# First full kernel for the three-layer pairwise-interaction tower: embedding gather, five-engine pipeline with counted semaphores, split-precision matmuls and top MLP

A Trainium2 kernel in raw Bass, reviewed for correctness before it was run.

## The reference

~~~python
import numpy as np
import jax
import jax.numpy as jnp
def _softmax(x, axis=-1):
    return jax.nn.softmax(x, axis=axis)
def _gelu(x):
    return jax.nn.gelu(x, approximate=True)
def _silu(x):
    return jax.nn.silu(x)
def _sigmoid(x):
    return jax.nn.sigmoid(x)
def _layernorm(x, axis=-1, eps=1e-05):
    m = jnp.mean(x, axis=axis, keepdims=True)
    v = jnp.var(x, axis=axis, keepdims=True)
    return (x - m) / jnp.sqrt(v + eps)
def _scatter_add(tgt, idx, src, axis=0):
    return tgt.at[idx].add(src)
def _segment_sum(src, seg, n):
    return jax.ops.segment_sum(src, seg, n)
kernel_name = 'mk_dlrm_tower_d1_rec_r8_c2f529'
def setup_inputs(seed: int=0):
    np.random.seed(seed)
    _w = jnp.asarray
    def _rec_inputs():
        import jax
        import jax.numpy as jnp
        _tk = jax.random.key(seed)
        dense_ctx = jax.random.normal(jax.random.fold_in(_tk, 190), (512, 16), jnp.float32)
        ids = jnp.stack([jax.random.randint(jax.random.fold_in(_tk, 200 + f), (512,), 0, v, jnp.int32) for f, v in enumerate([12500, 12500, 12500, 1000, 1250, 1000, 125000, 1000, 12500, 12500, 125000, 1000, 125000, 12500, 125000, 12500, 12500, 125000, 1250, 1250, 12500, 125000, 1000, 1000, 1250, 1250, 12500, 1250, 1000, 1250, 1250, 1000, 12500, 12500, 12500, 1000, 1250, 1000, 12500])], axis=1)
        tbl_0 = 0.05 * jax.random.normal(jax.random.fold_in(_tk, 500 + 0), (12500, 32), jnp.float32)
        tbl_1 = 0.05 * jax.random.normal(jax.random.fold_in(_tk, 500 + 1), (12500, 32), jnp.float32)
        tbl_2 = 0.05 * jax.random.normal(jax.random.fold_in(_tk, 500 + 2), (12500, 32), jnp.float32)
        tbl_3 = 0.05 * jax.random.normal(jax.random.fold_in(_tk, 500 + 3), (1000, 32), jnp.float32)
        tbl_4 = 0.05 * jax.random.normal(jax.random.fold_in(_tk, 500 + 4), (1250, 32), jnp.float32)
        tbl_5 = 0.05 * jax.random.normal(jax.random.fold_in(_tk, 500 + 5), (1000, 32), jnp.float32)
        tbl_6 = 0.05 * jax.random.normal(jax.random.fold_in(_tk, 500 + 6), (125000, 32), jnp.float32)
        tbl_7 = 0.05 * jax.random.normal(jax.random.fold_in(_tk, 500 + 7), (1000, 32), jnp.float32)
        tbl_8 = 0.05 * jax.random.normal(jax.random.fold_in(_tk, 500 + 8), (12500, 32), jnp.float32)
        tbl_9 = 0.05 * jax.random.normal(jax.random.fold_in(_tk, 500 + 9), (12500, 32), jnp.float32)
        tbl_10 = 0.05 * jax.random.normal(jax.random.fold_in(_tk, 500 + 10), (125000, 32), jnp.float32)
        tbl_11 = 0.05 * jax.random.normal(jax.random.fold_in(_tk, 500 + 11), (1000, 32), jnp.float32)
        tbl_12 = 0.05 * jax.random.normal(jax.random.fold_in(_tk, 500 + 12), (125000, 32), jnp.float32)
        tbl_13 = 0.05 * jax.random.normal(jax.random.fold_in(_tk, 500 + 13), (12500, 32), jnp.float32)
        tbl_14 = 0.05 * jax.random.normal(jax.random.fold_in(_tk, 500 + 14), (125000, 32), jnp.float32)
        tbl_15 = 0.05 * jax.random.normal(jax.random.fold_in(_tk, 500 + 15), (12500, 32), jnp.float32)
        tbl_16 = 0.05 * jax.random.normal(jax.random.fold_in(_tk, 500 + 16), (12500, 32), jnp.float32)
        tbl_17 = 0.05 * jax.random.normal(jax.random.fold_in(_tk, 500 + 17), (125000, 32), jnp.float32)
        tbl_18 = 0.05 * jax.random.normal(jax.random.fold_in(_tk, 500 + 18), (1250, 32), jnp.float32)
        tbl_19 = 0.05 * jax.random.normal(jax.random.fold_in(_tk, 500 + 19), (1250, 32), jnp.float32)
        tbl_20 = 0.05 * jax.random.normal(jax.random.fold_in(_tk, 500 + 20), (12500, 32), jnp.float32)
        tbl_21 = 0.05 * jax.random.normal(jax.random.fold_in(_tk, 500 + 21), (125000, 32), jnp.float32)
        tbl_22 = 0.05 * jax.random.normal(jax.random.fold_in(_tk, 500 + 22), (1000, 32), jnp.float32)
        tbl_23 = 0.05 * jax.random.normal(jax.random.fold_in(_tk, 500 + 23), (1000, 32), jnp.float32)
        tbl_24 = 0.05 * jax.random.normal(jax.random.fold_in(_tk, 500 + 24), (1250, 32), jnp.float32)
        tbl_25 = 0.05 * jax.random.normal(jax.random.fold_in(_tk, 500 + 25), (1250, 32), jnp.float32)
        tbl_26 = 0.05 * jax.random.normal(jax.random.fold_in(_tk, 500 + 26), (12500, 32), jnp.float32)
        tbl_27 = 0.05 * jax.random.normal(jax.random.fold_in(_tk, 500 + 27), (1250, 32), jnp.float32)
        tbl_28 = 0.05 * jax.random.normal(jax.random.fold_in(_tk, 500 + 28), (1000, 32), jnp.float32)
        tbl_29 = 0.05 * jax.random.normal(jax.random.fold_in(_tk, 500 + 29), (1250, 32), jnp.float32)
        tbl_30 = 0.05 * jax.random.normal(jax.random.fold_in(_tk, 500 + 30), (1250, 32), jnp.float32)
        tbl_31 = 0.05 * jax.random.normal(jax.random.fold_in(_tk, 500 + 31), (1000, 32), jnp.float32)
        tbl_32 = 0.05 * jax.random.normal(jax.random.fold_in(_tk, 500 + 32), (12500, 32), jnp.float32)
        tbl_33 = 0.05 * jax.random.normal(jax.random.fold_in(_tk, 500 + 33), (12500, 32), jnp.float32)
        tbl_34 = 0.05 * jax.random.normal(jax.random.fold_in(_tk, 500 + 34), (12500, 32), jnp.float32)
        tbl_35 = 0.05 * jax.random.normal(jax.random.fold_in(_tk, 500 + 35), (1000, 32), jnp.float32)
        tbl_36 = 0.05 * jax.random.normal(jax.random.fold_in(_tk, 500 + 36), (1250, 32), jnp.float32)
        tbl_37 = 0.05 * jax.random.normal(jax.random.fold_in(_tk, 500 + 37), (1000, 32), jnp.float32)
        tbl_38 = 0.05 * jax.random.normal(jax.random.fold_in(_tk, 500 + 38), (12500, 32), jnp.float32)
        _rk = jax.random.fold_in(_tk, 7)
        W_top1 = 0.049029 * jax.random.normal(jax.random.fold_in(_tk, 801), (416, 512), jnp.float32)
        W_top2 = 0.0441942 * jax.random.normal(jax.random.fold_in(_tk, 802), (512, 256), jnp.float32)
        W_top3 = 0.0625 * jax.random.normal(jax.random.fold_in(_tk, 803), (256, 1), jnp.float32)
        b_top1 = jnp.zeros((512,), jnp.float32)
        b_top2 = jnp.zeros((256,), jnp.float32)
        return (dense_ctx, ids, tbl_0, tbl_1, tbl_2, tbl_3, tbl_4, tbl_5, tbl_6, tbl_7, tbl_8, tbl_9, tbl_10, tbl_11, tbl_12, tbl_13, tbl_14, tbl_15, tbl_16, tbl_17, tbl_18, tbl_19, tbl_20, tbl_21, tbl_22, tbl_23, tbl_24, tbl_25, tbl_26, tbl_27, tbl_28, tbl_29, tbl_30, tbl_31, tbl_32, tbl_33, tbl_34, tbl_35, tbl_36, tbl_37, tbl_38, W_top1, b_top1, W_top2, b_top2, W_top3)
    dense_ctx, ids, tbl_0, tbl_1, tbl_2, tbl_3, tbl_4, tbl_5, tbl_6, tbl_7, tbl_8, tbl_9, tbl_10, tbl_11, tbl_12, tbl_13, tbl_14, tbl_15, tbl_16, tbl_17, tbl_18, tbl_19, tbl_20, tbl_21, tbl_22, tbl_23, tbl_24, tbl_25, tbl_26, tbl_27, tbl_28, tbl_29, tbl_30, tbl_31, tbl_32, tbl_33, tbl_34, tbl_35, tbl_36, tbl_37, tbl_38, W_top1, b_top1, W_top2, b_top2, W_top3 = _rec_inputs()
    def _L0_rec_setup():
        import jax, jax.numpy as jnp
        import numpy as np
        LAYER_SIZE = [200, 200, 200]
        SPLIT_HALF = True
        key = jax.random.key(seed)
        ks = jax.random.split(key, 8)
        B, F0, D = (256, 39, 32)
        field_nums = [F0]
        for i, s in enumerate(LAYER_SIZE):
            field_nums.append(s // 2 if SPLIT_HALF and i != len(LAYER_SIZE) - 1 else s)
        inp = {'x': jax.random.normal(ks[0], (B, F0, D), dtype=jnp.float32)}
        for i, s in enumerate(LAYER_SIZE):
            fan_in = field_nums[i] * F0
            scale = float(np.sqrt(6.0 / (fan_in + s)))
            inp[f'W{i}'] = jax.random.uniform(ks[1 + i], (fan_in, s), dtype=jnp.float32, minval=-scale, maxval=scale)
            inp[f'b{i}'] = jnp.zeros((s,), dtype=jnp.float32)
        return inp
    _L0_rec_all = _L0_rec_setup()
    _L0_rec_in = {k: v for k, v in _L0_rec_all.items() if k in ('W0', 'W1', 'W2', 'b0', 'b1', 'b2')}
    del _L0_rec_all
    return {'dense_ctx': dense_ctx, 'ids': ids, 'tbl_0': tbl_0, 'tbl_1': tbl_1, 'tbl_2': tbl_2, 'tbl_3': tbl_3, 'tbl_4': tbl_4, 'tbl_5': tbl_5, 'tbl_6': tbl_6, 'tbl_7': tbl_7, 'tbl_8': tbl_8, 'tbl_9': tbl_9, 'tbl_10': tbl_10, 'tbl_11': tbl_11, 'tbl_12': tbl_12, 'tbl_13': tbl_13, 'tbl_14': tbl_14, 'tbl_15': tbl_15, 'tbl_16': tbl_16, 'tbl_17': tbl_17, 'tbl_18': tbl_18, 'tbl_19': tbl_19, 'tbl_20': tbl_20, 'tbl_21': tbl_21, 'tbl_22': tbl_22, 'tbl_23': tbl_23, 'tbl_24': tbl_24, 'tbl_25': tbl_25, 'tbl_26': tbl_26, 'tbl_27': tbl_27, 'tbl_28': tbl_28, 'tbl_29': tbl_29, 'tbl_30': tbl_30, 'tbl_31': tbl_31, 'tbl_32': tbl_32, 'tbl_33': tbl_33, 'tbl_34': tbl_34, 'tbl_35': tbl_35, 'tbl_36': tbl_36, 'tbl_37': tbl_37, 'tbl_38': tbl_38, 'W_top1': W_top1, 'b_top1': b_top1, 'W_top2': W_top2, 'b_top2': b_top2, 'W_top3': W_top3, 'L0_rec_W0': _L0_rec_in['W0'], 'L0_rec_W1': _L0_rec_in['W1'], 'L0_rec_W2': _L0_rec_in['W2'], 'L0_rec_b0': _L0_rec_in['b0'], 'L0_rec_b1': _L0_rec_in['b1'], 'L0_rec_b2': _L0_rec_in['b2']}
def reference(dense_ctx, ids, tbl_0, tbl_1, tbl_2, tbl_3, tbl_4, tbl_5, tbl_6, tbl_7, tbl_8, tbl_9, tbl_10, tbl_11, tbl_12, tbl_13, tbl_14, tbl_15, tbl_16, tbl_17, tbl_18, tbl_19, tbl_20, tbl_21, tbl_22, tbl_23, tbl_24, tbl_25, tbl_26, tbl_27, tbl_28, tbl_29, tbl_30, tbl_31, tbl_32, tbl_33, tbl_34, tbl_35, tbl_36, tbl_37, tbl_38, W_top1, b_top1, W_top2, b_top2, W_top3, L0_rec_W0, L0_rec_W1, L0_rec_W2, L0_rec_b0, L0_rec_b1, L0_rec_b2):
    import jax
    import jax.numpy as jnp
    def _L0_rec_ref(x, W0, W1, W2, b0, b1, b2):
        import jax, jax.numpy as jnp
        import numpy as np
        LAYER_SIZE = [200, 200, 200]
        SPLIT_HALF = True
        Ws = [W0, W1, W2]
        bs = [b0, b1, b2]
        B, F0, D = x.shape
        hidden = x
        finals = []
        n_layers = len(LAYER_SIZE)
        for i in range(n_layers):
            z = jnp.einsum('bmd,bnd->bmnd', x, hidden).reshape(B, -1, D)
            cur = jnp.einsum('bcd,co->bod', z, Ws[i]) + bs[i][None, :, None]
            cur = jax.nn.relu(cur)
            if SPLIT_HALF and i != n_layers - 1:
                half = LAYER_SIZE[i] // 2
                hidden, direct = (cur[:, :half, :], cur[:, half:, :])
            else:
                direct = cur
                hidden = cur
            finals.append(direct)
        result = jnp.concatenate(finals, axis=1)
        return jnp.sum(result, axis=-1)
    e = jnp.stack([tbl_0[ids[:, 0]], tbl_1[ids[:, 1]], tbl_2[ids[:, 2]], tbl_3[ids[:, 3]], tbl_4[ids[:, 4]], tbl_5[ids[:, 5]], tbl_6[ids[:, 6]], tbl_7[ids[:, 7]], tbl_8[ids[:, 8]], tbl_9[ids[:, 9]], tbl_10[ids[:, 10]], tbl_11[ids[:, 11]], tbl_12[ids[:, 12]], tbl_13[ids[:, 13]], tbl_14[ids[:, 14]], tbl_15[ids[:, 15]], tbl_16[ids[:, 16]], tbl_17[ids[:, 17]], tbl_18[ids[:, 18]], tbl_19[ids[:, 19]], tbl_20[ids[:, 20]], tbl_21[ids[:, 21]], tbl_22[ids[:, 22]], tbl_23[ids[:, 23]], tbl_24[ids[:, 24]], tbl_25[ids[:, 25]], tbl_26[ids[:, 26]], tbl_27[ids[:, 27]], tbl_28[ids[:, 28]], tbl_29[ids[:, 29]], tbl_30[ids[:, 30]], tbl_31[ids[:, 31]], tbl_32[ids[:, 32]], tbl_33[ids[:, 33]], tbl_34[ids[:, 34]], tbl_35[ids[:, 35]], tbl_36[ids[:, 36]], tbl_37[ids[:, 37]], tbl_38[ids[:, 38]]], axis=1)
    z = _L0_rec_ref(e, L0_rec_W0, L0_rec_W1, L0_rec_W2, L0_rec_b0, L0_rec_b1, L0_rec_b2)
    z = z.reshape(z.shape[0], -1)
    h = jnp.concatenate([z, dense_ctx], axis=1)
    h = jnp.maximum(h @ W_top1 + b_top1, 0.0)
    h = jnp.maximum(h @ W_top2 + b_top2, 0.0)
    y = h @ W_top3
    return y
_drawn_inputs = setup_inputs
def setup_inputs(seed=0):
    import zlib
    import numpy as np
    out = dict(_drawn_inputs(seed))
    spreads = {'b_top1': (0.0, 2.0),
     'b_top2': (0.0, 2.0),
     'L0_rec_b0': (0.0, 0.612),
     'L0_rec_b1': (0.0, 0.8),
     'L0_rec_b2': (0.0, 2.0)}
    factors = {'tbl_0': 8.0,
     'tbl_1': 8.0,
     'tbl_2': 8.0,
     'tbl_3': 8.0,
     'tbl_4': 8.0,
     'tbl_5': 8.0,
     'tbl_6': 8.0,
     'tbl_7': 8.0,
     'tbl_8': 8.0,
     'tbl_9': 8.0,
     'tbl_10': 8.0,
     'tbl_11': 8.0,
     'tbl_12': 8.0,
     'tbl_13': 8.0,
     'tbl_14': 8.0,
     'tbl_15': 8.0,
     'tbl_16': 8.0,
     'tbl_17': 8.0,
     'tbl_18': 8.0,
     'tbl_19': 8.0,
     'tbl_20': 8.0,
     'tbl_21': 8.0,
     'tbl_22': 8.0,
     'tbl_23': 8.0,
     'tbl_24': 8.0,
     'tbl_25': 8.0,
     'tbl_26': 8.0,
     'tbl_27': 8.0,
     'tbl_28': 8.0,
     'tbl_29': 8.0,
     'tbl_30': 8.0,
     'tbl_31': 8.0,
     'tbl_32': 8.0,
     'tbl_33': 8.0,
     'tbl_34': 8.0,
     'tbl_35': 8.0,
     'tbl_36': 8.0,
     'tbl_37': 8.0,
     'tbl_38': 8.0,
     'L0_rec_W0': 8.0,
     'L0_rec_W1': 7.239,
     'L0_rec_W2': 4.642,
     'dense_ctx': 32.074}
    for name, (base, spread) in spreads.items():
        noise = np.random.default_rng([zlib.crc32(name.encode()), seed]).standard_normal(out[name].shape)
        drawn = base * np.exp(spread * noise) if base else spread * noise
        out[name] = jnp.asarray(drawn.astype(out[name].dtype))
    for name, factor in factors.items():
        out[name] = (out[name] * factor).astype(out[name].dtype)
    return out
~~~

## The kernel

A first version; none has passed the check yet.

The kernel gathers 39 embedding rows per sample into a DRAM scratch, then walks 32 chunks of 16 samples through three interaction layers. VectorE forms the products in PSUM. ScalarE and VectorE split them into high and low float32r parts, and TensorE contracts them with weights split the same way. Layer 0 of the next chunk runs between layers 1 and 2 of the current one so that the reload of hidden rows is hidden. The per-chunk sums collect in `mixed`, and a three-layer MLP then produces the output from SBUF that the main phase no longer uses.

~~~python
from contextlib import ExitStack
import concourse.bass as bass
from concourse import mybir
F32 = mybir.dt.float32
F32R = mybir.dt.float32r
I32 = mybir.dt.int32
U32 = mybir.dt.uint32
ALU = mybir.AluOpType
ACT = mybir.ActivationFunctionType
AX = mybir.AxisListType
BATCH, FIELDS, DIM = 512, 39, 32
HIDDEN, MIX = 100, 200
CONTEXT, TOP1, TOP2 = 16, 512, 256
P = 128
GROUPS, FIELD_TILES = 5, 8
LANES, HIDDEN_TILES = 25, 4
ROWS = GROUPS * LANES
CHUNK_BATCH = 16
CHUNK = CHUNK_BATCH * DIM
CHUNKS = BATCH // CHUNK_BATCH
CHUNKS_PER_GATHER = P // CHUNK_BATCH
UNIT = 2
UNITS_OF_LAYER = [FIELD_TILES // UNIT, FIELD_TILES * HIDDEN_TILES // UNIT, FIELD_TILES * HIDDEN_TILES // UNIT]
UNITS_PER_STEP = sum(UNITS_OF_LAYER)
PASSES_PER_STEP = 3
PRODUCT_SLOTS = 2
SPLIT_SLOTS = 3
assert UNITS_PER_STEP % PRODUCT_SLOTS == 0 and UNITS_PER_STEP % SPLIT_SLOTS == 0
def pair_runs():
    runs = []
    for g in range(GROUPS):
        for lane in range(3 * FIELD_TILES):
            field = FIELD_TILES * ((g + lane // FIELD_TILES) % GROUPS) + lane % FIELD_TILES
            p = g * LANES + lane
            if field >= FIELDS:
                continue
            if runs and runs[-1][0] + runs[-1][2] == p and runs[-1][1] + runs[-1][2] == field:
                runs[-1][2] += 1
            else:
                runs.append([p, field, 1])
    return runs
PAIR_RUNS = pair_runs()
class Pass:
    def __init__(self, layer, ahead, first_unit, index):
        self.layer = layer
        self.ahead = ahead
        self.first_unit = first_unit
        self.index = index
        self.units = UNITS_OF_LAYER[layer]
OPENING = Pass(0, 0, 0, 0)
def passes_of_step(last):
    first = [Pass(1, 0, UNITS_OF_LAYER[0], 1)]
    if not last:
        first.append(Pass(0, 1, first[-1].first_unit + first[-1].units, 2))
    return first + [Pass(2, 0, first[-1].first_unit + first[-1].units, first[-1].index + 1)]
def following(p, last):
    if p is None:
        return None, False
    ps = passes_of_step(last)
    at = [q.index for q in ps].index(p.index)
    if at + 1 < len(ps):
        return ps[at + 1], False
    return (None, False) if last else (Pass(1, 1, UNITS_OF_LAYER[0] + UNITS_PER_STEP, 1 + PASSES_PER_STEP), True)
def tower(nc, dense_t, ids, tables, w0, w0_mirror, w1, w2, cin_bias, w_top1, b_top1, w_top2, b_top2, w_top3, out):
    with ExitStack() as whole:
        def sb(stack, name, shape, dt=F32):
            return stack.enter_context(nc.sbuf_tensor(name, shape, dt))
        def sem(name):
            return whole.enter_context(nc.semaphore(name))
        x_rows = nc.dram_tensor("x_rows", (CHUNKS, FIELDS, CHUNK), F32, kind="Internal").ap()
        w_hi, w_lo = [], []
        for layer, tiles in enumerate([(1,), (HIDDEN_TILES,), (HIDDEN_TILES,)]):
            w_hi.append(sb(whole, f"w{layer}_hi", [P, tiles[0], FIELD_TILES, MIX], F32R))
            w_lo.append(sb(whole, f"w{layer}_lo", [P, tiles[0], FIELD_TILES, MIX], F32R))
        mixed = sb(whole, "mixed", [P, 4, BATCH])
        sums = sb(whole, "sums", [P, 4, CHUNK_BATCH])
        bias = sb(whole, "bias", [P, 3, 2])
        bias_top1 = sb(whole, "bias_top1", [P, TOP1 // P])
        bias_top2 = sb(whole, "bias_top2", [P, TOP2 // P])
        y_row = sb(whole, "y_row", [P, BATCH])
        gather_ids = sb(whole, "gather_ids", [P, FIELDS], I32)
        gathered = sb(whole, "gathered", [P, FIELDS, DIM])
        with ExitStack() as opening:
            raw0 = sb(opening, "raw0", [P, 1, FIELD_TILES, MIX])
            raw0m = sb(opening, "raw0m", [P, 1, FIELD_TILES, MIX])
            raw1 = sb(opening, "raw1", [P, HIDDEN_TILES, FIELD_TILES, MIX])
            raw2 = sb(opening, "raw2", [P, HIDDEN_TILES, FIELD_TILES, MIX])
        raw = [raw0, raw1, raw2]
        with ExitStack() as main:
            fields = [sb(main, f"fields{n}", [P, FIELD_TILES, CHUNK]) for n in range(2)]
            pair = sb(main, "pair", [P, CHUNK])
            hidden = [None] + [sb(main, f"hidden{n}", [P, HIDDEN_TILES, CHUNK]) for n in (1, 2)]
            activated = [sb(main, f"activated{n}", [P, CHUNK]) for n in (0, 1)]
            z_hi = [sb(main, f"z_hi{n}", [P, UNIT, CHUNK], F32R) for n in range(SPLIT_SLOTS)]
            z_lo = [sb(main, f"z_lo{n}", [P, UNIT, CHUNK], F32R) for n in range(SPLIT_SLOTS)]
        closing = whole.enter_context(ExitStack())
        top1 = sb(closing, "top1", [P, 4, TOP1])
        top1_context = sb(closing, "top1_context", [P, TOP1])
        context = sb(closing, "context", [P, BATCH])
        top2 = sb(closing, "top2", [P, TOP1 // P, TOP2])
        top3 = sb(closing, "top3", [P, TOP2 // P])
        t1 = sb(closing, "t1", [P, TOP1 // P, BATCH])
        t2 = sb(closing, "t2", [P, TOP2 // P, BATCH])
        z = [whole.enter_context(nc.psum_tensor(f"z{n}", [P, UNIT, CHUNK], F32)) for n in range(PRODUCT_SLOTS)]
        mix = [whole.enter_context(nc.psum_tensor(f"mix{n}", [P, 2, CHUNK], F32)) for n in range(2)]
        raw_loaded = [sem(f"raw_loaded{n}") for n in range(4)]
        small_loaded = sem("small_loaded")
        w0_folded = sem("w0_folded")
        w_hi_made = sem("w_hi_made")
        w_lo_made = sem("w_lo_made")
        padding_zero = sem("padding_zero")
        ids_loaded = sem("ids_loaded")
        rows_gathered = sem("rows_gathered")
        rows_stored = sem("rows_stored")
        chunks_stored = sem("chunks_stored")
        fields_loaded = [sem(f"fields_loaded{n}") for n in range(2)]
        pair_loaded = sem("pair_loaded")
        hidden_loaded = [None] + [[sem(f"hidden{n}_loaded{j}") for j in range(HIDDEN_TILES)] for n in (1, 2)]
        products_made = sem("products_made")
        hi_made = sem("hi_made")
        lo_made = sem("lo_made")
        units_mixed = sem("units_mixed")
        passes_activated = sem("passes_activated")
        hidden_activated = [sem(f"hidden_activated{n}") for n in (0, 1)]
        passes_summed = sem("passes_summed")
        sums_stored = [sem(f"sums_stored{n}") for n in range(3)]
        top_loaded = sem("top_loaded")
        t1_mixed, t1_made = sem("t1_mixed"), sem("t1_made")
        t2_mixed, t2_made = sem("t2_mixed"), sem("t2_made")
        y_mixed, y_made, y_stored = sem("y_mixed"), sem("y_made"), sem("y_stored")
        waits_passed = {"sp": sem("sp_waits_passed"), "pool": sem("pool_waits_passed")}
        block = whole.enter_context(nc.Block())
        def wait_alone(engine, name, semaphore, count):
            engine.wait_ge(semaphore, count)
            engine.sem_inc(waits_passed[name], 1)
        def over_steps(engine, step):
            step(0, 0, True, False)
            with engine.Fori(1, CHUNKS - 2, 2) as c:
                step(c, 1, False, False)
                step(c + 1, 0, False, False)
            step(CHUNKS - 1, 1, False, True)
        def direct_halves(layer):
            return [(0, 2), (1, 3)] if layer == 2 else [(1, layer)]
        @block.sync
        def _(sp):
            for n, (tile, source) in enumerate([(raw0, w0), (raw0m, w0_mirror), (raw1, w1), (raw2, w2)]):
                sp.dma_start(tile[0:ROWS], source).then_inc(raw_loaded[n], 16)
            sp.dma_start(bias[0:HIDDEN], cin_bias).then_inc(small_loaded, 16)
            sp.dma_start(bias_top1[:], b_top1).then_inc(small_loaded, 16)
            sp.dma_start(bias_top2[:], b_top2).then_inc(small_loaded, 16)
            def load_fields(c, parity):
                wait_alone(sp, "sp", chunks_stored, c + 1)
                for g in range(GROUPS):
                    n = min(FIELD_TILES, FIELDS - FIELD_TILES * g)
                    rows = x_rows[bass.ds(c, 1), FIELD_TILES * g:FIELD_TILES * g + n, :]
                    sp.dma_start(fields[parity][LANES * g:LANES * (g + 1), 0:n, :],
                                 rows.to_broadcast([LANES, n, CHUNK])).then_inc(fields_loaded[parity], 16)
                for p, f, n in PAIR_RUNS:
                    sp.dma_start(pair[p:p + n, :],
                                 x_rows[bass.ds(c, 1), f:f + n, :].rearrange("c f s -> (c f) s")).then_inc(pair_loaded, 16)
            def spread_hidden(layer, c):
                wait_alone(sp, "sp", hidden_activated[layer - 1], c + 1)
                for j in range(HIDDEN_TILES):
                    for g in range(GROUPS):
                        sp.dma_start(hidden[layer][LANES * g:LANES * (g + 1), j, :],
                                     activated[layer - 1][LANES * j:LANES * (j + 1), :]
                                     ).then_inc(hidden_loaded[layer][j], 16)
            def store_sums(layer, c, passes):
                wait_alone(sp, "sp", passes_summed, passes)
                k, n = direct_halves(layer)[0][1], len(direct_halves(layer))
                sp.dma_start(mixed[0:HIDDEN, k:k + n, bass.ds(c * CHUNK_BATCH, CHUNK_BATCH)],
                             sums[0:HIDDEN, k:k + n, :]).then_inc(sums_stored[layer], 16)
            sp.wait_ge(padding_zero, 3)
            load_fields(0, 0)
            spread_hidden(1, 0)
            def step(c, parity, first, last):
                if first:
                    store_sums(0, 0, 1)
                if not last:
                    if not first:
                        wait_alone(sp, "sp", products_made, c * UNITS_PER_STEP + UNITS_OF_LAYER[0])
                    load_fields(c + 1, 1 - parity)
                if not first:
                    store_sums(2, c - 1, c * PASSES_PER_STEP + 1)
                spread_hidden(2, c)
                store_sums(1, c, c * PASSES_PER_STEP + 2)
                if not last:
                    spread_hidden(1, c + 1)
                    store_sums(0, c + 1, c * PASSES_PER_STEP + 3)
            over_steps(sp, step)
            store_sums(2, CHUNKS - 1, CHUNKS * PASSES_PER_STEP)
            sp.wait_ge(y_made, 1)
            sp.dma_start(out, y_row[0:1, :]).then_inc(y_stored, 16)
            sp.wait_ge(y_stored, 16)
        @block.gpsimd
        def _(pool):
            with pool.Fori(0, BATCH // P) as part:
                pool.dma_start(gather_ids[:], ids[bass.ds(part * P, P), :]).then_inc(ids_loaded, 16)
                wait_alone(pool, "pool", ids_loaded, part * 16 + 16)
                for f in range(FIELDS):
                    pool.indirect_dma_start(
                        out=gathered[:, f, :], out_offset=None, in_=tables[f],
                        in_offset=bass.IndirectOffsetOnAxis(ap=gather_ids[:, f:f + 1].bitcast(U32), axis=0),
                    ).then_inc(rows_gathered, 16)
                wait_alone(pool, "pool", rows_gathered, part * (16 * FIELDS) + 16 * FIELDS)
                for k in range(CHUNKS_PER_GATHER):
                    pool.dma_start(
                        x_rows[bass.ds(part * CHUNKS_PER_GATHER + k, 1), :, :].rearrange(
                            "c f (b d) -> b (c f) d", d=DIM),
                        gathered[k * CHUNK_BATCH:(k + 1) * CHUNK_BATCH, :, :]).then_inc(rows_stored, 16)
                wait_alone(pool, "pool", rows_stored, part * (16 * CHUNKS_PER_GATHER) + 16 * CHUNKS_PER_GATHER)
                pool.sem_inc(chunks_stored, CHUNKS_PER_GATHER)
        @block.scalar
        def _(act):
            for layer in range(3):
                if layer == 0:
                    act.wait_ge(w0_folded, 1)
                else:
                    act.wait_ge(raw_loaded[layer + 1], 16)
                for j in range(1 if layer == 0 else HIDDEN_TILES):
                    act.activation(w_hi[layer][0:ROWS, j], raw[layer][0:ROWS, j], ACT.Copy).then_inc(w_hi_made, 1)
            act.wait_ge(small_loaded, 48)
            def make_hi(c, unit):
                u = c * UNITS_PER_STEP + unit
                act.wait_ge(products_made, u + 1)
                if not isinstance(u, int) or u >= SPLIT_SLOTS:
                    act.wait_ge(units_mixed, u + 1 - SPLIT_SLOTS)
                act.activation(z_hi[unit % SPLIT_SLOTS][0:ROWS], z[unit % PRODUCT_SLOTS][0:ROWS],
                               ACT.Copy).then_inc(hi_made, 1)
            def activate(c, p, set_):
                act.wait_ge(units_mixed, c * UNITS_PER_STEP + p.first_unit + p.units)
                if p.layer < 2:
                    act.activation(activated[p.layer][0:HIDDEN], mix[set_][0:HIDDEN, 0], ACT.Relu,
                                   bias=bias[0:HIDDEN, p.layer, 0:1]).then_inc(hidden_activated[p.layer], 1)
                else:
                    act.activation(mix[set_][0:HIDDEN, 0], mix[set_][0:HIDDEN, 0], ACT.Relu,
                                   bias=bias[0:HIDDEN, p.layer, 0:1])
                act.activation(mix[set_][0:HIDDEN, 1], mix[set_][0:HIDDEN, 1], ACT.Relu,
                               bias=bias[0:HIDDEN, p.layer, 1:2]).then_inc(passes_activated, 1)
            for unit in range(OPENING.units):
                make_hi(0, unit)
            activate(0, OPENING, 0)
            def step(c, parity, first, last):
                before = None if first else (c - 1, passes_of_step(False)[-1])
                for p in passes_of_step(last):
                    for n in range(p.units):
                        needs_it = last and p.layer == 2
                        if before and n == (0 if needs_it else SPLIT_SLOTS - 1):
                            activate(*before, (parity * PASSES_PER_STEP + p.index - 1) % 2)
                        make_hi(c, p.first_unit + n)
                    before = (c, p)
            over_steps(act, step)
            activate(CHUNKS - 1, passes_of_step(True)[-1], (PASSES_PER_STEP * CHUNKS - 1) % 2)
            act.wait_ge(products_made, CHUNKS * UNITS_PER_STEP)
            act.dma_start(top1[0:HIDDEN], w_top1[0:4 * HIDDEN, :].rearrange("(k p) n -> p k n", p=HIDDEN)
                          ).then_inc(top_loaded, 16)
            act.dma_start(top1_context[0:CONTEXT], w_top1[4 * HIDDEN:, :]).then_inc(top_loaded, 16)
            act.dma_start(context[0:CONTEXT], dense_t).then_inc(top_loaded, 16)
            act.dma_start(top2[:], w_top2.rearrange("(k p) n -> p k n", p=P)).then_inc(top_loaded, 16)
            act.dma_start(top3[:], w_top3).then_inc(top_loaded, 16)
            for m in range(TOP1 // P):
                act.wait_ge(t1_mixed, m + 1)
                act.activation(t1[:, m], mix[m // 2][:, m % 2], ACT.Relu, bias=bias_top1[:, m:m + 1]).then_inc(t1_made, 1)
            for m in range(TOP2 // P):
                act.wait_ge(t2_mixed, m + 1)
                act.activation(t2[:, m], z[0][:, m], ACT.Relu, bias=bias_top2[:, m:m + 1]).then_inc(t2_made, 1)
            act.wait_ge(y_mixed, 1)
            act.activation(y_row[0:1, :], z[1][0:1, 0], ACT.Copy).then_inc(y_made, 1)
        @block.vector
        def _(dve):
            dve.wait_ge(raw_loaded[0], 16)
            dve.wait_ge(raw_loaded[1], 16)
            dve.tensor_tensor(raw0[0:ROWS], raw0[0:ROWS], raw0m[0:ROWS], ALU.add).then_inc(w0_folded, 1)
            tiles = 0
            for layer in range(3):
                for j in range(1 if layer == 0 else HIDDEN_TILES):
                    tiles += 1
                    dve.wait_ge(w_hi_made, tiles)
                    dve.tensor_tensor(w_lo[layer][0:ROWS, j], raw[layer][0:ROWS, j],
                                      w_hi[layer][0:ROWS, j].bitcast(F32), ALU.subtract).then_inc(w_lo_made, 1)
            dve.wait_ge(w_lo_made, tiles)
            first_row = (FIELDS // FIELD_TILES) * LANES // 32 * 32
            for n in range(2):
                dve.memset(fields[n][first_row:P, FIELD_TILES - 1, :], 0.0).then_inc(padding_zero, 1)
            dve.memset(pair[:], 0.0).then_inc(padding_zero, 1)
            def make_products(c, p, n, parity):
                j, i = divmod(n * UNIT, FIELD_TILES)
                chunk = c + p.ahead
                if n == 0:
                    if p.layer == 0:
                        dve.wait_ge(pair_loaded, chunk * (16 * len(PAIR_RUNS)) + 16 * len(PAIR_RUNS))
                        dve.wait_ge(fields_loaded[parity], (chunk - parity) * (8 * GROUPS) + 16 * GROUPS)
                if p.layer == 0:
                    other = pair[0:ROWS, :]
                else:
                    if i == 0:
                        dve.wait_ge(hidden_loaded[p.layer][j], chunk * (16 * GROUPS) + 16 * GROUPS)
                    other = hidden[p.layer][0:ROWS, j, :]
                unit = p.first_unit + n
                u = c * UNITS_PER_STEP + unit
                if not isinstance(u, int) or u >= PRODUCT_SLOTS:
                    dve.wait_ge(lo_made, u + 1 - PRODUCT_SLOTS)
                dve.tensor_tensor(z[unit % PRODUCT_SLOTS][0:ROWS], fields[parity][0:ROWS, i:i + UNIT, :],
                                  other.unsqueeze(1).to_broadcast([ROWS, UNIT, CHUNK]),
                                  ALU.mult).then_inc(products_made, 1)
            def make_lo(c, unit):
                u = c * UNITS_PER_STEP + unit
                dve.wait_ge(hi_made, u + 1)
                if not isinstance(u, int) or u >= SPLIT_SLOTS:
                    dve.wait_ge(units_mixed, u + 1 - SPLIT_SLOTS)
                dve.tensor_tensor(z_lo[unit % SPLIT_SLOTS][0:ROWS], z[unit % PRODUCT_SLOTS][0:ROWS],
                                  z_hi[unit % SPLIT_SLOTS][0:ROWS].bitcast(F32), ALU.subtract).then_inc(lo_made, 1)
            def sum_columns(c, p, set_):
                chunk = c + p.ahead
                dve.wait_ge(passes_activated, c * PASSES_PER_STEP + p.index + 1)
                if not isinstance(chunk, int) or chunk > 0:
                    dve.wait_ge(sums_stored[p.layer], chunk * 16)
                for half, k in direct_halves(p.layer):
                    last = dve.tensor_reduce(sums[0:HIDDEN, k, :],
                                             mix[set_][0:HIDDEN, half].rearrange("p (b d) -> p b d", d=DIM),
                                             AX.X, ALU.add)
                last.then_inc(passes_summed, 1)
            def run(c, p, parity, after, after_parity, needs_it, before, set_):
                for n in range(p.units):
                    if n + 1 < p.units:
                        make_products(c, p, n + 1, parity)
                    elif after and not needs_it:
                        make_products(c, after, 0, after_parity)
                    make_lo(c, p.first_unit + n)
                    if before and n == SPLIT_SLOTS:
                        sum_columns(*before, set_)
            layer1 = passes_of_step(False)[0]
            make_products(0, OPENING, 0, 0)
            run(0, OPENING, 0, layer1, 0, True, None, 0)
            sum_columns(0, OPENING, 0)
            make_products(0, layer1, 0, 0)
            def step(c, parity, first, last):
                before = None if first else (c - 1, passes_of_step(False)[-1])
                for p in passes_of_step(last):
                    after, _ = following(p, last)
                    needs_it = last and p.layer == 1
                    run(c, p, (parity + p.ahead) % 2, after, after and (parity + after.ahead) % 2, needs_it,
                        before, (parity * PASSES_PER_STEP + p.index - 1) % 2)
                    if needs_it:
                        make_products(c, after, 0, parity)
                    before = (c, p)
            over_steps(dve, step)
            sum_columns(CHUNKS - 1, passes_of_step(True)[-1], (PASSES_PER_STEP * CHUNKS - 1) % 2)
        @block.tensor
        def _(pe):
            pe.wait_ge(w_lo_made, 1)
            def mix_pass(c, p, set_):
                if not isinstance(c, int) or c * PASSES_PER_STEP + p.index >= 2:
                    pe.wait_ge(passes_summed, c * PASSES_PER_STEP + p.index - 1)
                for n in range(p.units):
                    unit = p.first_unit + n
                    slot = unit % SPLIT_SLOTS
                    u = c * UNITS_PER_STEP + unit
                    for part, (z_part, w_parts) in enumerate([(z_hi, (w_hi, w_lo)), (z_lo, (w_hi,))]):
                        pe.wait_ge(hi_made if part == 0 else lo_made, u + 1)
                        for k in range(UNIT):
                            j, i = divmod(n * UNIT + k, FIELD_TILES)
                            for w in w_parts:
                                for half in range(2):
                                    mm = pe.matmul(mix[set_][0:HIDDEN, half],
                                                   w[p.layer][0:ROWS, j, i, HIDDEN * half:HIDDEN * (half + 1)],
                                                   z_part[slot][0:ROWS, k, :],
                                                   start=(n == 0 and part == 0 and k == 0 and w is w_hi),
                                                   stop=(n == p.units - 1 and part == 1 and k == UNIT - 1))
                    mm.then_inc(units_mixed, 1)
            mix_pass(0, OPENING, 0)
            pe.wait_ge(w_lo_made, 1 + 2 * HIDDEN_TILES)
            def step(c, parity, first, last):
                for p in passes_of_step(last):
                    mix_pass(c, p, (parity * PASSES_PER_STEP + p.index) % 2)
            over_steps(pe, step)
            pe.wait_ge(top_loaded, 16 * 5)
            for n in range(3):
                pe.wait_ge(sums_stored[n], 16 * CHUNKS)
            for m in range(TOP1 // P):
                columns = slice(P * m, P * (m + 1))
                pe.matmul(mix[m // 2][:, m % 2], top1_context[0:CONTEXT, columns], context[0:CONTEXT, :],
                          start=True, stop=False)
                for k in range(4):
                    mm = pe.matmul(mix[m // 2][:, m % 2], top1[0:HIDDEN, k, columns], mixed[0:HIDDEN, k, :],
                                   start=False, stop=(k == 3))
                mm.then_inc(t1_mixed, 1)
            for m in range(TOP2 // P):
                for k in range(TOP1 // P):
                    if m == 0:
                        pe.wait_ge(t1_made, k + 1)
                    mm = pe.matmul(z[0][:, m], top2[:, k, P * m:P * (m + 1)], t1[:, k], start=(k == 0),
                                   stop=(k == TOP1 // P - 1))
                mm.then_inc(t2_mixed, 1)
            for k in range(TOP2 // P):
                pe.wait_ge(t2_made, k + 1)
                mm = pe.matmul(z[1][0:1, 0], top3[:, k:k + 1], t2[:, k], start=(k == 0), stop=(k == TOP2 // P - 1))
            mm.then_inc(y_mixed, 1)
def lay_out(inputs):
    import numpy as np
    pad = GROUPS * FIELD_TILES
    arrays = {"dense_t": np.ascontiguousarray(np.asarray(inputs["dense_ctx"]).T), "ids": np.asarray(inputs["ids"])}
    for f in range(FIELDS):
        arrays[f"tbl_{f}"] = np.asarray(inputs[f"tbl_{f}"])
    raw = np.asarray(inputs["L0_rec_W0"]).reshape(FIELDS, FIELDS, MIX)
    w0 = np.zeros((ROWS, 1, FIELD_TILES, MIX), raw.dtype)
    w0_mirror = np.zeros_like(w0)
    for g in range(GROUPS):
        m = slice(FIELD_TILES * g, min(FIELD_TILES * (g + 1), FIELDS))
        n_m = m.stop - m.start
        for turn in range(3):
            other = (g + turn) % GROUPS
            n = slice(FIELD_TILES * other, min(FIELD_TILES * (other + 1), FIELDS))
            p = g * LANES + turn * FIELD_TILES
            n_n = n.stop - n.start
            w0[p:p + n_n, 0, 0:n_m] = raw[m, n].transpose(1, 0, 2)
            if turn:
                w0_mirror[p:p + n_n, 0, 0:n_m] = raw[n, m]
    arrays["w0"], arrays["w0_mirror"] = w0, w0_mirror
    for layer in (1, 2):
        raw = np.asarray(inputs[f"L0_rec_W{layer}"]).reshape(FIELDS, HIDDEN, MIX)
        padded = np.zeros((pad, HIDDEN, MIX), raw.dtype)
        padded[:FIELDS] = raw
        tiled = padded.reshape(GROUPS, FIELD_TILES, HIDDEN_TILES, LANES, MIX).transpose(0, 3, 2, 1, 4)
        arrays[f"w{layer}"] = np.ascontiguousarray(tiled.reshape(ROWS, HIDDEN_TILES, FIELD_TILES, MIX))
    arrays["cin_bias"] = np.ascontiguousarray(
        np.stack([np.asarray(inputs[f"L0_rec_b{n}"]).reshape(2, HIDDEN).T for n in range(3)], axis=1))
    arrays["w_top1"] = np.asarray(inputs["W_top1"])
    arrays["b_top1"] = np.ascontiguousarray(np.asarray(inputs["b_top1"]).reshape(TOP1 // P, P).T)
    arrays["w_top2"] = np.asarray(inputs["W_top2"])
    arrays["b_top2"] = np.ascontiguousarray(np.asarray(inputs["b_top2"]).reshape(TOP2 // P, P).T)
    arrays["w_top3"] = np.ascontiguousarray(np.asarray(inputs["W_top3"]).reshape(TOP2 // P, P).T)
    return arrays
def kernel(**inputs):
    import concourse.bacc as bacc
    from concourse.bass_utils import run_bass_kernel_spmd
    nc = bacc.Bacc("TRN2", target_bir_lowering=False, num_devices=1)
    arrays = lay_out(inputs)
    aps = {name: nc.dram_tensor(name, a.shape, mybir.dt.from_np(a.dtype), kind="ExternalInput").ap()
           for name, a in arrays.items()}
    out = nc.dram_tensor("out", (BATCH, 1), F32, kind="ExternalOutput").ap()
    tables = [aps.pop(f"tbl_{f}") for f in range(FIELDS)]
    tower(nc, tables=tables, out=out.rearrange("b one -> one b"), **aps)
    result = run_bass_kernel_spmd(nc, [arrays], core_ids=[0])
    return result.results[0]["out"]
~~~

## The check

The check is the build for the chip, then a run in the instruction-level simulator with its race detector on. The run must end, and the outputs must be finite and agree with the reference within bounds. The ways it can end:

A. it passes
B. a data race: two accesses to the same memory (SBUF, PSUM or DRAM) that nothing orders, a PSUM bank conflict among them
C. a semaphore race: a wait that different increments can meet, or an increment or clear that is not ordered with a wait and can change what the wait sees
D. deadlock or hang: instructions wait on each other for ever, whether the build finds the cycle, the simulator stops, or the run times out
E. NaN or inf turns up in an output or on the way
F. wrong values: finite, but they differ from the reference by more than the check allows
G. a read of memory that was never written or still holds another tile's data, or an access out of bounds
H. the build refuses the kernel: no space, an operand or instruction that the hardware rules do not allow, or a check of the builder such as low-precision accumulation
I. the chip stops the program with an error

## The review, before the run

**Space.** The whole-kernel tensors take about 130.9 KB per partition. `opening` adds 64.0 KB, `main` 79.9 KB and `closing` 28.7 KB, all at one base. The peak is about 210.8 KB against about 208 KiB, the usable size the Trainium skill's SBUF page gives. It fits with about 2 KB left. PSUM is 2×2 banks for `z` and 2×2 for `mix`, exactly eight.

**Overlaid regions.**
- `raw*` lies under `fields`, `pair`, `hidden` and `z_hi`. VectorE passes `dve.wait_ge(w_lo_made, tiles)` with tiles = 9 before its memsets. SP starts its field loads only after `padding_zero` reaches 3.
- `closing` ends near offset 28.7 K, inside the two `fields` buffers (32 K). ScalarE waits for `products_made` ≥ 1152 before loading it.

**Counts.** Units per step are 4+16+16 = 36, divisible by 2 and 3, so static slots agree with the global unit. Step c covers units 36c+4 to 36c+39. The last step ends at 1151, so 1152 matches the final wait. Pass numbers run 0 to 95. `store_sums` waits at 3c+1, 3c+2 and 3c+3 match layer 2 of c−1, layer 1 of c and layer 0 of c+1. `Fori(1, 30, 2)` gives c = 1, 3, …, 29, hence steps 1 to 30.

**z, z_hi, z_lo.** A product into `z[u%2]` waits `lo_made` ≥ u−1, which implies both readers of unit u−2 are done. `z_hi` and `z_lo` of unit u wait `units_mixed` ≥ u−2, so unit u−3 has been consumed. Concurrent VectorE and ScalarE accesses use different slots, hence different banks.

**mix.** Pass q waits `passes_summed` ≥ q−1, so pass q−2 has been activated and summed. The set is q%2 in every engine. Only the second activation increments `passes_activated`; ScalarE's in-order completion covers the first.

**fields and pair.** SP reloads after `products_made` ≥ 36c+4, past every read of chunk c−1's fields and chunk c's pair. In step 0 that wait is skipped, but `store_sums(0, 0, 1)` precedes the load and implies that the opening products finished. Seven pair runs give 112 per chunk. The `fields_loaded` formula gives 80 per load of one parity.

**hidden and activated.** Each of the four `hidden_loaded` counts is waited at `i == 0`. The next `activate` into the same tile waits for units that follow those products, so the spread DMAs have finished reading. The next spread likewise follows the last read of `hidden`.

**DMA semaphores.** Every repeated group sharing a semaphore is waited in full before the next group is issued: 39 gathers, 8 stores, 5 field loads, 7 pair loads, 5 spreads. This avoids the hazard the skill's DMA page describes for shared counts. `sums_stored` has one transfer in flight per layer.

**Deadlock.** The tight place is layer 2's first product, emitted before the low part of unit 23. It needs layer 1's activation, which ScalarE issues before the high part of unit 22. That needs only `units_mixed` ≥ 36c+20, whose low parts are already made. SP's earlier waits in the step are met during layer 1. The last step moves both sides with `needs_it`.

**Layout.** Turns 0 to 2 over five groups cover each unordered group pair once, and the mirror is added only for turns 1 and 2. The weight transposes match partition 25g+lane, tile j and field i. Field 39 and lane 24 are zero from the memsets. Direct halves land in `mixed` in the reference's order.

**PSUM accumulation.** Each half is a separate bank, with one `start` on its first matmul and `stop` on its last. Closing groups restart their banks.

**Numerics.** Only the low×low term is dropped, which should be far below tolerance if float32r writes round as intended.

**Least trust.** Build acceptance deserves the least: float32r outputs from ScalarE and VectorE, register-valued waits, a dynamic SBUF destination in `mixed`, and the 2 KB margin. No line shown breaks a rule.

Chances: A 0.64, B 0.09, C 0.04, D 0.04, E 0.01, F 0.05, G 0.02, H 0.10, I 0.01.

Forecast: A

## The result

The version passed the check.

## Why

The run is one pass with nothing left out, so the reasons below come from the code. Every "would have" is not run.

**SBUF overlay.** `raw*` and `main` start at the same offset, and `raw*` covers about 64,000 bytes of it. VectorE's `dve.wait_ge(w_lo_made, tiles)` counts nine tiles. Each needed its `w_hi` first, so both engines have finished with `raw*` before any memset. SP holds its first field load behind `sp.wait_ge(padding_zero, 3)`. The nine subtracts also stand before this wait in VectorE's own program, and the ninth cannot start until `w_hi_made` reaches 9, so what the wait adds is that the subtracts have completed before the memsets start.

**Field reload.** In steps 1 to 30, before loading chunk c+1, SP waits for `c * UNITS_PER_STEP + UNITS_OF_LAYER[0]`, which is 36c+4. The last reads of that `fields` buffer are layer 2 of step c−1, whose final unit is 36c+3. The wait is exact. With the `+ UNITS_OF_LAYER[0]` dropped, four products could still be reading while the reload lands.

**Product and split slots.** A product of unit u waits `lo_made` ≥ u−1. The low part of unit u−2 waited for its high part, so both readers of that `z` slot have ended. The split tiles wait `units_mixed` ≥ u−2, so TensorE has finished unit u−3. Since 36 is divisible by 2 and by 3, `unit % SPLIT_SLOTS` agrees with the global count in every trip.

**PSUM banks.** Each `z` or `mix` tile is two banks and together they fill all eight. Pass q on TensorE waits `passes_summed` ≥ q−1, so pass q−2 on the same set is finished. Each half has its own bank and only one `start` in a pass, so no group clears another's bits, the hazard that the Trainium skill's PSUM page describes.

**Progress.** In a step that is not the last, VectorE issues unit 24, layer 2's first product, before the low part of unit 23. It waits for `hidden_loaded[2][0]`. The sum of layer 1 comes after it on VectorE. SP calls `spread_hidden(2, c)` before `store_sums(1, c, ...)`. In the opposite order, SP would wait for that sum, the sum would stand behind unit 24, and unit 24 would wait for SP's spread. ScalarE's part also fits: it activates layer 1 before the high part of unit 22, needing only units up to 19 mixed. The last step has no layer 0 pass between, so `needs_it` moves both sides.

**Padding.** Field 39 does not exist, so group 4 loads seven slots. The memset from partition 96 fills the eighth, and later loads never touch it in rows 100–124. Rows 96–99 are then overwritten by group 3's load, ordered by `padding_zero`. `pair` is cleared whole, which covers lane 24 and the skipped lanes. Without these, the products would have read bytes that these tiles never wrote and that last held `raw1`.

**Values.** The three products hi×hi, hi×lo and lo×hi kept the result inside the bounds. The evidence does not give the size of the margin, nor how much the split contributes. It also does not isolate the effect of the separate waits in `wait_alone`.

## On a chip

A run on a chip is not shown. In layer 2 the first ReLU and the first `tensor_reduce` carry no increment of their own and rely on in-order completion before the second one's increment; the Trainium skill's PSUM page calls these queues strict FIFO, but no chip run of this code confirms it. How float32r rounds on the chip, and whether the 39 gathers queued on the Pool queue fit its descriptor space, is settled by nothing shown.

## The review in hindsight

The forecast was right. What decided it was working the waits out in unit numbers: 36c+4 against the last reader of `fields`, `lo_made` ≥ u−1 for `z`, and `passes_summed` ≥ q−1 for `mix`.

The deadlock paragraph is right but leaves one thing unsaid. It checks ScalarE's side and says "SP's earlier waits in the step are met during layer 1", but it does not state that layer 1's sum stands behind layer 2's first product on VectorE. The order of `spread_hidden(2, c)` and `store_sums(1, c, ...)` on SP is therefore essential. The conclusion holds, but the line that closes it is not quoted.

The overlay list is also short. By the same sizes, `activated` starts at offset 51,200 and ends at 55,296, so it lies under `raw*` as well. It is protected because every write to it follows products that VectorE issues after the nine-tile wait.

## What to carry to other kernels

In a pipeline of counted semaphores, write each release count next to the number of the last reader; here 36c+4 against unit 36c+3 leaves nothing spare. For progress, list each engine's instructions in issue order and check both the wait that feeds an instruction and whatever stands behind it. Where several DMAs share a semaphore, check that the full count is waited for before the next group is issued, since a smaller count does not show which bytes have landed.
